# A change to a kernel

A Trainium2 kernel in Tile. Each change is traced through the code before it is run; then its result is given, and at the end why.

## The inputs

From the reference program:

~~~python
kernel_name = 'mk_gnn_preln_d1_gnn_r8_e6f850'
def setup_inputs(seed: int=0):
    np.random.seed(seed)
    _w = jnp.asarray
    def _rec_inputs():
        import jax
        import jax.numpy as jnp
        _gk = jax.random.key(seed)
        x = -0.000202 + 1 * jax.random.normal(jax.random.fold_in(_gk, 1), (12500, 128), jnp.float32)
        _s = jax.random.randint(jax.random.fold_in(_gk, 2), (200000,), 0, 12500, jnp.int32)
        _d = jax.random.randint(jax.random.fold_in(_gk, 3), (200000,), 0, 12500, jnp.int32)
        _loop = jnp.arange(12500, dtype=jnp.int32)
        src = jnp.concatenate([_s, _d, _loop])
        dst = jnp.concatenate([_d, _s, _loop])
        _o = jnp.argsort(dst, stable=True)
        src = src[_o]
        dst = dst[_o]
        edge_attr_20 = -8.62073e-06 + 0.999901 * jax.random.normal(jax.random.fold_in(_gk, 12), (412500, 20), jnp.float32)
        edge_weight = jax.random.uniform(jax.random.fold_in(_gk, 13), (412500,), jnp.float32, 0.0, 0.999999)
        return (x, src, dst, edge_attr_20, edge_weight)
    x, src, dst, edge_attr_20, edge_weight = _rec_inputs()
    def _L0_gnn_setup():
        import jax, jax.numpy as jnp
        import numpy as np
        N_ATOMS = 6250
        N_EDGES = 200000
        N_ATOM_BASIS = 128
        N_RBF = 20
        N_FILTERS = 128
        LOG2 = 0.6931471805599453
        def ssp(x):
            return jax.nn.softplus(x) - LOG2
        key = jax.random.key(seed)
        ks = jax.random.split(key, 16)
        x = jax.random.normal(ks[0], (N_ATOMS, N_ATOM_BASIS), dtype=jnp.float32)
        f_ij = jax.random.normal(ks[1], (N_EDGES, N_RBF), dtype=jnp.float32)
        rcut_ij = jax.random.uniform(ks[2], (N_EDGES,), dtype=jnp.float32)
        idx_i = jnp.sort(jax.random.randint(ks[3], (N_EDGES,), 0, N_ATOMS))
        idx_j = jax.random.randint(ks[4], (N_EDGES,), 0, N_ATOMS)
        s = lambda fi: 1.0 / np.sqrt(fi)
        W_in2f = jax.random.normal(ks[5], (N_ATOM_BASIS, N_FILTERS), dtype=jnp.float32) * s(N_ATOM_BASIS)
        W_f1 = jax.random.normal(ks[6], (N_RBF, N_FILTERS), dtype=jnp.float32) * s(N_RBF)
        b_f1 = jnp.zeros((N_FILTERS,), dtype=jnp.float32)
        W_f2 = jax.random.normal(ks[7], (N_FILTERS, N_FILTERS), dtype=jnp.float32) * s(N_FILTERS)
        b_f2 = jnp.zeros((N_FILTERS,), dtype=jnp.float32)
        W_o1 = jax.random.normal(ks[8], (N_FILTERS, N_ATOM_BASIS), dtype=jnp.float32) * s(N_FILTERS)
        b_o1 = jnp.zeros((N_ATOM_BASIS,), dtype=jnp.float32)
        W_o2 = jax.random.normal(ks[9], (N_ATOM_BASIS, N_ATOM_BASIS), dtype=jnp.float32) * s(N_ATOM_BASIS)
        b_o2 = jnp.zeros((N_ATOM_BASIS,), dtype=jnp.float32)
        return {'x': x, 'f_ij': f_ij, 'rcut_ij': rcut_ij, 'idx_i': idx_i, 'idx_j': idx_j, 'W_in2f': W_in2f, 'W_f1': W_f1, 'b_f1': b_f1, 'W_f2': W_f2, 'b_f2': b_f2, 'W_o1': W_o1, 'b_o1': b_o1, 'W_o2': W_o2, 'b_o2': b_o2}
    _L0_gnn_all = _L0_gnn_setup()
    _L0_gnn_in = {k: v for k, v in _L0_gnn_all.items() if k in ('W_in2f', 'W_f1', 'b_f1', 'W_f2', 'b_f2', 'W_o1', 'b_o1', 'W_o2', 'b_o2')}
    del _L0_gnn_all
    return {'x': x, 'src': src, 'dst': dst, 'edge_attr_20': edge_attr_20, 'edge_weight': edge_weight, 'L0_gnn_W_in2f': _L0_gnn_in['W_in2f'], 'L0_gnn_W_f1': _L0_gnn_in['W_f1'], 'L0_gnn_b_f1': _L0_gnn_in['b_f1'], 'L0_gnn_W_f2': _L0_gnn_in['W_f2'], 'L0_gnn_b_f2': _L0_gnn_in['b_f2'], 'L0_gnn_W_o1': _L0_gnn_in['W_o1'], 'L0_gnn_b_o1': _L0_gnn_in['b_o1'], 'L0_gnn_W_o2': _L0_gnn_in['W_o2'], 'L0_gnn_b_o2': _L0_gnn_in['b_o2']}
~~~

## The kernel

This version passes the check below. Parts that the changes do not touch are left out, as marked.

~~~python
from contextlib import ExitStack
import concourse.bass as bass
import concourse.tile as tile
from concourse import mybir
from concourse.ap import dram_disjoint_views
from concourse.masks import make_identity
from concourse._compat import with_exitstack
F32 = mybir.dt.float32
BF16 = mybir.dt.bfloat16
F16 = mybir.dt.float16
I32 = mybir.dt.int32
AF = mybir.ActivationFunctionType
ALU = mybir.AluOpType
PSUM = bass.MemoryType.PSUM
P = 128
TG = 16
CH = 512
NCHUNK = TG * P // CH
QT = CH // P
# ... lines 20 to 25 left out
WR = 32
UT = 6
BIG = float(1 << 11)
# ... lines 29 to 54 left out
):
    nc = tc.nc
    N, D = x.shape
    NG, _, RBF, _ = f_t.shape
    NT = NG * TG
# ... lines 60 to 62 left out
    parts = next(n for n in range(3, SUMT + 1) if SUMT % n == 0)
    const = ctx.enter_context(tc.tile_pool(name="const", bufs=1))
# ... lines 65 to 67 left out
    assert sum(SEGS) == NG
    NCH = ceil_div(n_edges, CH)
    class Segment:
        def __init__(self, k):
            self.g0 = sum(SEGS[:k])
            self.c0 = self.g0 * NCHUNK
            self.c1 = min((self.g0 + SEGS[k]) * NCHUNK, NCH)
            own = [c * CH * N // n_edges for c in (self.c0, self.c1)]
# ... lines 76 to 83 left out
            self.rows = self.row(NBLK)
            self.table = tc.dram_tile([self.rows, RW], F32, name=f"slots{k}")
            self.views = dram_disjoint_views(self.table[:, :], VIEWS + 1)
            self.clears = []
            self.cleared = self.c0 + (self.c1 - self.c0) // 2 if k == 0 else self.c0
# ... lines 89 to 92 left out
    def sbuf(name, shape, dtype=F32):
        return const.tile(shape, dtype, name=name)
    def spread(t, n):
        return t[:, None, :].to_broadcast([t.shape[0], n, P])
    QN = QT * P
    NQ = ceil_div(N, QN)
    NC = NG * NCHUNK
    NPART = ceil_div(NC, P)
    WP = 3 * WR
    tables = [(0, QN)]
    for q in range(NQ):
        start = max(0, q * QN - NEAR)
        tables.append((start, (q + 1) * QN + NEAR + P - start))
    table_of = []
    for c in range(NC):
        n = c * CH * N // n_edges
        table_of.append(0 if n < QN - NEAR - P else min(n // QN, NQ - 1) + 1)
    ident = sbuf("ident", [P, P])
    eps = sbuf("eps", [P, 1])
    half = sbuf("half", [P, 1])
    win, wf1, wf2, wo1, wo2 = (sbuf(n, [P, P]) for n in ("win", "wf1", "wf2", "wo1", "wo2"))
    bf1, nbf1, bo1 = (sbuf(n, [P, 1]) for n in ("bf1", "nbf1", "bo1"))
    bf2, bo2 = (sbuf(n, [P, P]) for n in ("bf2", "bo2"))
    before = sbuf("before", [P, P])
    spare = sbuf("spare", [P, 1])
    prow = sbuf("prow", [WP, 1])
    ones = sbuf("ones", [P, 1])
# ... lines 120 to 130 stand in the diff
    h3 = tc.dram_tile([NTILE * P, 3 * P], BF16, name="h3")
    h3_t = [tc.dram_tile([r, 3 * P], BF16, name=f"h3_{i}") for i, (_, r) in enumerate(tables)]
    rel_d = tc.dram_tile([NC, CH], BF16, name="rel_d")
    sums = tc.dram_tile([SUMT * P, P], F32, name="sums")
    segs = [Segment(k) for k in range(len(SEGS))]
    ln = ctx.enter_context(tc.tile_pool(name="ln", bufs=2))
    state = ctx.enter_context(tc.tile_pool(name="state", bufs=1))
    early_room = state.tile([P, NTILE * P], F32, name="early_room", tag="agg")
    parts_c = [(c0, min(P, NC - c0)) for c0 in range(0, NC, P)]
# ... lines 140 to 143 left out
    heads = [slice(0, FIRST), slice(FIRST, NC)]
    shifts = [sbuf(f"shift{i}", [1, h.stop - h.start], I32) for i, h in enumerate(heads)]
# ... lines 146 to 148 left out
    base, last_w, strays, kept_in = (early_row(k) for k in range(1, 5))
    def load_x(q):
        n = min(QT, NTILE - q * QT)
        full = min(n, N // P - q * QT)
        xb = ln.tile([P, QT, P], F32, name="xb")
        if full < n:
            nc.vector.memset(xb[:, full:n, :], 0.0)
            nc.sync.dma_start(xb[:N % P, full, :], x[q * QN + full * P:N, :])
        if full:
            nc.sync.dma_start(xb[:, :full, :], x[q * QN:q * QN + full * P, :]
                              .rearrange("(c p) f -> p c f", p=P))
        return xb
# ... lines 161 to 175 stand in the diff
        nc.vector.tensor_scalar(kept_in[:, h], strays[:, h], 0.0, None, op0=ALU.max)
        nc.vector.tensor_tensor(kept_in[:, h], kept_in[:, h], last_w[:, h], op=ALU.min)
        nc.vector.tensor_copy(shifts[i], kept_in[:, h])
        nc.vector.tensor_tensor(strays[:, h], strays[:, h], kept_in[:, h], op=ALU.not_equal)
        nc.vector.tensor_reduce(bad[:, NFLAG - 1 - i:NFLAG - i], strays[:, h],
                                axis=mybir.AxisListType.X, op=ALU.max)
    def part_load(k):
        c0, n = parts_c[k]
        nc.sync.dma_start(dc[k][:n, :], dst_c[c0:c0 + n, :])
    def relative(k):
        n = parts_c[k][1]
        d0 = ln.tile([P, 1], F32, name="d0")
        nc.vector.tensor_copy(d0[:n, :], dc[k][:n, 0:1])
        nc.vector.tensor_scalar(rel[:n, k, :], dc[k][:n, :], d0[:n, :], None, op0=ALU.subtract)
    def rel_store(k):
        c0, n = parts_c[k]
        nc.sync.dma_start(rel_d[c0:c0 + n, :], rel[:n, k, :])
    def ranges(psum):
        ends = ln.tile([P, 2, NPART], F32, name="ends", bufs=1)
        for i, op in enumerate((ALU.max, ALU.min)):
            for k in range(NPART):
                nc.vector.tensor_reduce(ends[:, i, k:k + 1], rel[:, k, :],
                                        axis=mybir.AxisListType.X, op=op)
                yield
        nc.vector.tensor_scalar(ends[:, 0, :], ends[:, 0, :], float(WR), None, op0=ALU.is_ge)
        nc.vector.tensor_scalar(ends[:, 1, :], ends[:, 1, :], 0.0, None, op0=ALU.is_lt)
        worst = ln.tile([P, 1], F32, name="worst_rel", bufs=1)
        nc.vector.tensor_reduce(worst, ends, axis=mybir.AxisListType.XY, op=ALU.max)
        nbad = psum.tile([P, QT, P], F32, name="nbad", tag="acc")[:1, 0, :1]
        nc.tensor.matmul(nbad, worst, ones, start=True, stop=True)
        nc.vector.tensor_copy(bad[:, NFLAG - 3:NFLAG - 2], nbad)
    def constants():
        early[0] = load_x(0)
        part_load(0)
        first_load(0)
        nc.sync.dma_start(win, w_in2f)
        for j in range(NCHUNK):
            nc.sync.dma_start(wf1[32 * j:32 * j + RBF, :], w_f1)
        nc.scalar.preload_act_table_set("natural_log_exp_and_others")
        nc.scalar.dma_start(bf1, b_f1[:, None])
# ... lines 216 to 222 stand in the diff
                       allow_small_or_imprecise_dtypes=True)
        nc.gpsimd.memset(after, 1.0)
        nc.gpsimd.affine_select(out=after, in_=after, compare_op=ALU.is_ge, fill=0.0, base=-1,
                                pattern=[[1, P]], channel_multiplier=-1)
        nc.gpsimd.memset(zero, 0.0)
        nc.gpsimd.memset(before, 1.0)
        nc.gpsimd.affine_select(out=before, in_=before, compare_op=ALU.is_ge, fill=0.0, base=-1,
# ... lines 230 to 243 stand in the diff
        nc.vector.tensor_copy(prow, prow_i)
        nc.vector.scalar_tensor_tensor(after, ident, BIG, after, op0=ALU.mult, op1=ALU.add)
# ... lines 246 to 262 stand in the diff
        nc.sync.dma_start(bo1, b_o1[:, None])
        nc.sync.dma_start(bo2, b_o2[None, :].to_broadcast([P, P]))
    early = {}
    def make_h(q, psum):
        n = min(QT, NTILE - q * QT)
        xb = early.pop(q, None)
        if xb is None:
            xb = load_x(q)
            for _ in range(3):
                yield
        st = ln.tile([P, QT, 6], F32, name="st")
        mv = ln.tile([P, QT, 2], F32, name="mv")
# ... lines 275 to 277 left out
        rs = ln.tile([P, QT], F32, name="rs")
        nc.scalar.activation(rs[:, :n], mv[:, :n, 1], AF.Ln, bias=eps)
        nc.scalar.activation(rs[:, :n], rs[:, :n], AF.Exp, scale=-0.5)
        yield
        ve = ln.tile([P, QT], F32, name="ve")
        nc.vector.tensor_scalar(ve[:, :n], mv[:, :n, 1], EPS, -0.5, op0=ALU.add, op1=ALU.mult)
        r2 = ln.tile([P, QT], F32, name="r2")
# ... lines 285 to 291 left out
        yield
        xps = psum.tile([P, QT, P], F32, name="xps", tag="acc")
        for i in range(n):
            nc.tensor.transpose(xps[:, i, :], xb[:, i, :], ident)
        xT = ln.tile([P, QT, P], F32, name="xT")
        nc.scalar.activation(xT[:, :n, :], xps[:, :n, :], AF.Relu)
        yield
        hps = psum.tile([P, QT, P], F32, name="hps", tag="acc")
        for i in range(n):
            nc.tensor.matmul(hps[:, i, :], xT[:, i, :], win, start=True, stop=True)
        hb = ln.tile([P, QT, 3, P], BF16, name="hb")
        nc.scalar.activation(hb[:, :n, 0, :], hps[:, :n, :], AF.Copy)
        yield
        left = ln.tile([P, QT, P], F32, name="left")
        nc.vector.tensor_sub(left[:, :n, :], hps[:, :n, :], hb[:, :n, 0, :])
        nc.scalar.activation(hb[:, :n, 1, :], left[:, :n, :], AF.Copy)
        yield
        nc.vector.tensor_sub(hb[:, :n, 2, :], left[:, :n, :], hb[:, :n, 1, :])
        for (b, rows), table in zip(tables, h3_t):
            lo = max(0, b - q * QN) // P
            hi = min(n, (b + rows - q * QN) // P)
            if lo < hi:
# ... lines 314 to 317 left out
                if b + rows == QN:
                    yield
            if q == NQ - 1:
                for r in range(NTILE * P - b, rows, P):
# ... lines 322 to 326 left out
        yield
    def softplus_parts(a, r, z, bias):
        nc.scalar.activation(a, z, AF.Abs, bias=bias)
        nc.scalar.activation(r, z, AF.Relu, bias=bias)
# ... lines 331 to 333 left out
    def softplus_logs(a):
        nc.scalar.activation(a, a, AF.Exp, scale=-1.0)
        nc.scalar.activation(a, a, AF.Ln, bias=half, scale=0.5)
    def finish(t0, n, sT, quad, psum):
        n0 = t0 * P
        full = min(n, N // P - t0)
        rest = N - n0 - full * P if full < n else 0
        xo = quad.tile([P, QT, P], F32, name="xo", bufs=6)
        pieces = []
        if full:
            pieces.append((P, slice(0, full), slice(n0, n0 + full * P)))
        if rest:
            pieces.append((rest, slice(full, n), slice(n0 + full * P, N)))
        for p, cs, rows in pieces:
            nc.sync.dma_start(xo[:p, cs, :], x[rows, :].rearrange("(c p) f -> p c f", p=p))
        yield
        z = psum.tile([P, 2, CH], F32, name="z_out", tag="z")[:, 0, :n * P]
        nc.tensor.matmul(z, wo1, sT, start=True, stop=True)
        a_n = quad.tile([P, 2, CH], F32, name="a_out", tag="a", bufs=2)[:, 0, :n * P]
        r_n = quad.tile([P, 2, CH], F32, name="r_out", tag="r", bufs=3)[:, 0, :n * P]
        softplus_parts(a_n, r_n, z, bo1)
        softplus_logs(a_n)
        yield
        nc.vector.tensor_add(r_n, r_n, a_n)
        for p, cs, rows in pieces:
            xi = xo[:p, cs, :]
            nc.vector.tensor_add(xi, xi, spread(bo2[:p, :], xi.shape[1]))
        yield
        v = psum.tile([P, QT, P], F32, name="v_out", tag="v", bufs=3)
        for i in range(n):
            nc.tensor.matmul(v[:, i, :], r_n[:, i * P:(i + 1) * P], wo2, start=True, stop=True)
        yield
        for p, cs, rows in pieces:
            xi = xo[:p, cs, :]
            nc.vector.tensor_add(xi, xi, v[:p, cs, :])
        yield
        for p, cs, rows in pieces:
            nc.sync.dma_start(out[rows, :].rearrange("(c p) f -> p c f", p=p), xo[:p, cs, :])
    def anyway(edge, quad, psum):
        none = edge.tile([P, SUMT // parts * P], F32, name="none", bufs=1)
        nc.vector.memset(none, 0.0)
        rows = sums[:, :].rearrange("(p a c) f -> a p (c f)", p=P, a=parts)
        for a in range(parts):
            nc.sync.dma_start(rows[a], none)
        with tc.For_i(0, NG, 1) as g:
            f = edge.tile([P, CH], F32, name="f")
            for j in range(NCHUNK):
# ... lines 381 to 383 left out
            for name, t in (("src", src_t), ("dst", dst_t)):
                e = edge.tile([P, TG], I32, name=name)
                nc.sync.dma_start(e, t[:, bass.ds(g * TG, TG)])
                ends.append(e)
# ... lines 388 to 391 left out
            a = edge.tile([P, NCHUNK, CH], F32, name="a")
            r = edge.tile([P, NCHUNK, CH], F32, name="r")
            for c in range(NCHUNK):
                z = psum.tile([P, 2, CH], F32, name="z")[:, 0, :]
# ... lines 396 to 402 left out
            for t in range(TG):
                c, i = divmod(t, QT)
                nodes = psum.tile([P, P], F32, name="nodes")
                nc.tensor.transpose(nodes, src[:, t:t + 1].to_broadcast([P, P]), ident)
                same = quad.tile([P, P], F32, name="same")
# ... lines 408 to 413 left out
                one = slice(t, t + 1)
# ... lines 415 to 423 left out
                v = psum.tile([P, P], F32, name="v", bufs=3)
# ... lines 425 to 431 left out
                acc = psum.tile([P, P], F32, name="acc")
# ... lines 433 to 438 left out
        for t0 in range(0, NTILE, QT):
# ... lines 440 to 442 left out
            tps = psum.tile([P, QT, P], F32, name="t_out", tag="nodes")
# ... lines 444 to 447 left out
            for _ in finish(t0, n, sT[:, :n, :].rearrange("p c f -> p (c f)"), quad, psum):
                pass
    with tc.tile_pool(name="edge", bufs=2) as edge, tc.tile_pool(
        name="quad", bufs=3
    ) as quad, tc.tile_pool(name="psum", bufs=1, space=PSUM) as psum, tc.tile_pool(name="state_ps", bufs=1, space=PSUM) as state_ps:
        NB = 2
        SB = 8
# ... lines 455 to 459 left out
        def clear(seg):
            todo = []
            def put(b, e, low):
# ... lines 463 to 465 left out
                for q in range(0, 2 * (e - b), P):
                    n = min(P, 2 * (e - b) - q)
                    for r in range(low, half - low, ZN * ZR):
                        w = min(ZN * ZR, half - low - r)
                        todo.append((
                            v[q:q + n, r * RW:(r + w) * RW].rearrange("r (k f) -> r k f", f=ZR * RW),
                            zero[:n, None, :].to_broadcast([n, w // ZR, ZR * RW])))
# ... lines 473 to 476 left out
            for b in range(full, NBLK):
# ... lines 478 to 480 left out
                for r in range(2):
                    r0 = seg.row(b) + r * half + low
                    todo.append((seg.views[VIEWS][r0:r0 + n * ZR, :]
                                 .rearrange("(q c) f -> q (c f)", c=ZR), zero[:n, :]))
            return todo
        class Group:
            def __init__(self, g):
                self.g = g
                self.seg = next(s for s in segs if s.g0 * NCHUNK <= g * NCHUNK < s.c1)
                self.n = min(NCHUNK, NCH - g * NCHUNK)
                if g % NB == 0:
                    f = edge.tile([P, NB, CH], F32, name="f")
                    for j in range(NCHUNK):
# ... lines 494 to 498 left out
                if i % SB == 0:
                    w = min(SB, ceil_div(self.seg.c1, NCHUNK) - g) * TG
                    cols = slice(g * TG, g * TG + w)
# ... lines 502 to 507 left out
                self.at = slice(i % SB * TG, (i % SB + 1) * TG)
                if g == 0:
                    rel_store(0)
                self.rel = edge.tile([WP, NCHUNK, CH], BF16, name="rel", bufs=4)
                nc.sync.dma_start(self.rel, rel_d[g * NCHUNK:(g + 1) * NCHUNK, :][None, :, :]
                                  .to_broadcast([WP, NCHUNK, CH]))
# ... lines 514 to 516 left out
            def rows(self, c):
                k = self.g * NCHUNK + c
                t = table_of[k]
                i = int(k >= FIRST)
                at = k - heads[i].start
                self.near[c] = edge.tile([WP, P], BF16, name="near", bufs=8)
                start = nc.sync.value_load(shifts[i][0:1, at:at + 1], min_val=0,
                                           max_val=tables[t][1] - WR)
                nc.sync.dma_start(self.near[c], h3_t[t][bass.ds(start, WR), :]
                                  .rearrange("r (k f) -> (r k) f", f=P))
            def columns(self):
                if len(self.cols) == 3:
                    w, src_i, _ = self.cols
                    part = edge.tile([P, SB * TG], I32, name="part")
                    nc.vector.tensor_scalar(part[:, :w], src_i[:, :w], 7, None,
                                            op0=ALU.logical_shift_right)
                    blk = edge.tile([P, SB * TG], F32, name="blk")
                    nc.vector.tensor_copy(blk[:, :w], part[:, :w])
                    nc.vector.tensor_scalar(src_i[:, :w], src_i[:, :w], P - 1, None,
                                            op0=ALU.bitwise_and)
                    place = edge.tile([P, SB * TG], F32, name="place")
                    nc.vector.tensor_copy(place[:, :w], src_i[:, :w])
                    seg = self.seg
                    row = edge.tile([P, 2, SB * TG], F32, name="row_of")
                    for i in range(2):
                        r = row[:, i, :w]
                        nc.vector.tensor_scalar(r, blk[:, :w], float(i - seg.b0), 0.0,
                                                op0=ALU.add, op1=ALU.max)
                        nc.vector.tensor_scalar(r, r, float(seg.b1 - seg.b0), float(P),
                                                op0=ALU.min, op1=ALU.mult)
                        nc.vector.scalar_tensor_tensor(r, blk[:, :w], float(seg.T * P), r,
                                                       op0=ALU.mult, op1=ALU.add)
                    row_t = row[:, :, :w].rearrange("p i (c t) -> p i c t", t=QT)
                    start = edge.tile([P, SB * TG], F32, name="start")
                    start_t = start[:, :w].rearrange("p (c t) -> p c t", t=QT)
                    nc.vector.tensor_copy(start_t[:, :, 0], row_t[:, 0, :, 0])
                    nc.vector.tensor_add(start_t[:, :, 1:3], row_t[:, 0, :, 1:3],
                                         row_t[:, 1, :, 1:3])
                    for t, half in ((1, -1.0), (2, 0.0)):
                        nc.vector.tensor_scalar(start_t[:, :, t], start_t[:, :, t], 0.5,
                                                seg.T * P / 2 + half, op0=ALU.mult, op1=ALU.add)
                    nc.vector.tensor_scalar(start_t[:, :, 3], row_t[:, 1, :, 3],
                                            seg.T * P - 1.0, None, op0=ALU.add)
                    self.cols += [blk, place, start]
                self.rcut, self.blk, self.place, self.start = (t[:, self.at] for t in self.cols[2:])
            def hidden(self, c):
                z = psum.tile([P, 2, CH], F32, name="z")
                for k in range(2):
                    rows = slice(32 * (c + k), 32 * (c + k) + RBF)
                    nc.tensor.matmul(z[:, k, :], wf1[rows, :], self.f[rows, :],
                                     start=True, stop=True)
                a = quad.tile([P, 2, CH], F32, name="a", bufs=2)
                nc.scalar.activation(a, z, AF.Abs, bias=bf1)
                nc.scalar.activation(a, a, AF.Exp, scale=-1.0)
                self.pair[c] = z, a
            def hidden_log(self, c):
                _, a = self.pair[c]
                nc.scalar.activation(a, a, AF.Ln, bias=half, scale=0.5)
            def hidden_end(self, c):
                z, a = self.pair[c]
                r = quad.tile([P, 2, CH], F32, name="r")
                nc.vector.scalar_tensor_tensor(r, z, nbf1, a, op0=ALU.max, op1=ALU.add)
                self.pair[c] = r
            def blocks(self, c):
                inb = quad.tile([P, QT, NBLK], F16, name="inb")
                nc.vector.tensor_tensor(
                    inb, count_ps[:, None, :NBLK].to_broadcast([P, QT, NBLK]),
                    self.blk[:, c * QT:(c + 1) * QT, None].to_broadcast([P, QT, NBLK]),
                    op=ALU.is_equal)
                self.inb[c] = inb.rearrange("p t b -> p (t b)")
            def rank(self, c):
                seg = self.seg
                if c == 0:
                    self.top = edge.tile([P, TG], F32, name="top")
                    self.slot = edge.tile([P, TG], I32, name="slot", bufs=4)
                k = self.g * NCHUNK + c
                if k > seg.c0:
                    self.pass_on()
                if k == seg.cleared and k > seg.c0:
                    used = self.used()
                    self.limit(6 * len(segs), ALU.is_gt, seg.low, used[:, :, :NBLK - 1])
                    self.limit(6 * len(segs) + 1, ALU.is_gt, seg.low_last, used[:, :, NBLK - 1:])
                nc.tensor.matmul(free, after, self.inb[c], start=k == seg.c0, stop=False,
                                 skip_group_check=True)
                kept["inb"] = self.inb[c]
            def rank_end(self, c):
                nc.vector.tensor_reduce(self.top[:, c * QT:(c + 1) * QT], free_v,
                                        axis=mybir.AxisListType.X, op=ALU.max)
                seg = self.seg
                if self.g * NCHUNK + c == seg.c1 - 1:
                    self.pass_on()
                    i = 6 * segs.index(seg)
                    used = self.used()
                    self.limit(i, ALU.is_lt, seg.low, used[:, :, :NBLK - 1])
                    self.limit(i + 1, ALU.is_lt, seg.low_last, used[:, :, NBLK - 1:])
                    both = used.rearrange("p (r t) b -> p r t b", t=2)
                    nc.vector.tensor_add(both[:, :, 0, :], both[:, :, 0, :], both[:, :, 1, :])
                    for b0, b1 in ((0, seg.b0), (seg.b0, seg.b1), (seg.b1, NBLK)):
                        i += 1
# ... lines 616 to 629 stand in the diff
                                 skip_group_check=True)
            def used(self):
                used = state.tile([1, QT, NBLK], F32, name="used")
                nc.vector.tensor_copy(used.rearrange("p t b -> p (t b)"), free[0:1, :])
                return used
            def limit(self, k, op, bound, used):
# ... lines 636 to 638 left out
                nc.vector.tensor_scalar(bad[:, k:k + 1], ext, float(bound), None, op0=op)
            def window(self, c):
                at = quad.tile([WP, CH], BF16, name="at")
                nc.vector.tensor_tensor(at, prow_ps.to_broadcast([WP, CH]), self.rel[:, c, :],
                                        op=ALU.is_equal)
                self.at_w = at
# ... lines 645 to 653 stand in the diff
            def value(self, c, v):
                r = self.pair[c // 2 * 2][:, c % 2, :]
                for i in range(QT):
                    nc.tensor.matmul(v[:, i, :], r[:, i * P:(i + 1) * P], wf2,
                                     start=False, stop=True, skip_group_check=True)
                return v
            def pick(self, c, at, ps):
                near = self.near.pop(c)
                for i in range(QT):
                    nc.tensor.matmul(ps[:, i, :], at[:, i * P:(i + 1) * P], near,
                                     start=i == 0, stop=i == QT - 1, skip_group_check=True)
            def picked(self, c, ps):
                hg = quad.tile([P, QT, P], F32, name="hg", bufs=2)
# ... lines 667 to 671 left out
            def message(self, c, v, hg):
                if c % 2 == 0:
                    kept["o"] = quad.tile([P, 2 * QT, RW], F32, name="o", bufs=4)
# ... lines 675 to 679 left out
                for i in range(QT):
                    j = c * QT + i
                    put = nc.gpsimd.indirect_dma_start(
                        out=views[j % VIEWS],
                        out_offset=bass.IndirectOffsetOnAxis(ap=self.slot[:, j:j + 1], axis=0),
# ... lines 685 to 687 left out
                    if i == 0 and self.g * NCHUNK + c == self.seg.cleared:
# ... lines 689 to 694 left out
        class Collect:
            def __init__(self, seg):
                self.seg = seg
                self.units = []
                b = 0
                while b < NBLK:
                    T = seg.tiles(b)
                    n = next(n for n in (4, 2, 1) if n == 1 or n * T <= UT and b % n == 0
# ... lines 703 to 705 left out
                    self.units += [(b, n, t0, t1 - t0) for t0, t1 in zip(cuts, cuts[1:])]
                    b += n
                self.m, self.to, self.acc, self.done, self.kept = {}, {}, {}, [], []
            def load(self, u):
                if u >= len(self.units):
                    return
                b, nb, t0, nt = self.units[u]
                T, r = self.seg.tiles(b), self.seg.row(b)
                m = edge.tile([P, UT, RW], F32, name="m", bufs=5)
# ... lines 715 to 720 left out
            def compare(self, u):
                _, nb, _, nt = self.units[u]
                n = nb * nt
                to = edge.tile([P, UT, P], F32, name="to", bufs=3)
                nc.vector.tensor_tensor(to[:, :n, :], count_ps[:, None, :].to_broadcast([P, n, P]),
                                        self.m[u][:, :n, P:].to_broadcast([P, n, P]),
                                        op=ALU.is_equal)
                self.to[u] = to
            def add(self, u):
                b0, nb, t0, nt = self.units[u]
                m, to = self.m.pop(u), self.to.pop(u)
                for j in range(nb * nt):
                    b, t = b0 + j // nt, t0 + j % nt
                    i = b % QT
                    if i == 0 and t == 0:
                        self.acc[b // QT] = psum.tile([P, QT, P], F32, name="acc")
                    nc.tensor.matmul(self.acc[b // QT][:, i, :], m[:, j, :P], to[:, j, :],
                                     start=t == 0, stop=t == self.seg.tiles(b) - 1)
                    if t == self.seg.tiles(b) - 1 and (i == QT - 1 or b == NBLK - 1):
                        self.done.append(b)
                        owed.append(self)
            def ends(self, u):
                b0, nb, t0, nt = self.units[u]
                b = b0 + nb - 1
                return t0 + nt == self.seg.tiles(b) and (b % QT == QT - 1 or b == NBLK - 1)
            def keep(self):
                for b in self.done:
# ... lines 748 to 750 left out
                        kept["agg"] = state.tile([P, NBLK, P], F32, name="agg")
                    sums_b = kept["agg"][:, b0:b + 1, :]
                    if self.seg is segs[0]:
                        nc.scalar.activation(sums_b, acc[:, :b + 1 - b0, :], AF.Copy)
                    else:
                        nc.vector.tensor_add(sums_b, sums_b, acc[:, :b + 1 - b0, :])
# ... lines 757 to 793 stand in the diff
            for c in owed:
                c.keep()
            owed.clear()
            if has(k + 1):
                g, c = of(k + 1)
                vs[k + 1] = g.value(c, bs.pop(k + 1))
                ps = psum.tile([P, QT, P], F32, name="picked", tag="v", bufs=3)
                g.pick(c, ats.pop(k + 1), ps)
            if has(k + 2):
                bs[k + 2] = of(k + 2)[0].bias(of(k + 2)[1])
            if has(k + 1):
# ... lines 805 to 830 stand in the diff
        AHEAD = 3
        clears = [(seg, d) for seg in segs for d in clear(seg)]
        due = [seg.cleared - 20 if seg is segs[0] else seg.c0 - 10 for seg in segs]
        todo = [sum(seg is s for s, _ in clears) for seg in segs]
        t0, i = 0, 0
        while i < len(segs):
            j = max(range(i, len(segs)), key=lambda j: sum(todo[i:j + 1]) / (due[j] - t0))
            n = sum(todo[i:j + 1])
            for m in range(n):
                zeros.setdefault(t0 + m * (due[j] - t0) // n, []).append(clears.pop(0))
            t0, i = due[j], j + 1
        at = [seg.c1 + 9 for seg in segs[:-1]]
        work = [sum(seg.tiles(b) for b in range(NBLK)) for seg in segs[:-1]]
        end = NCH + 6
        rate = {}
        while len(rate) < len(at):
            n = len(at) - len(rate)
            j = max(range(n), key=lambda j: sum(work[j:n]) / (end - at[j]))
            for i in range(j, n):
                rate[i] = sum(work[j:n]) / (end - at[j])
            end = at[j]
        pos = 0.0
        todo = []
        for i, c in enumerate(collects[:-1]):
            for u, (_, nb, _, nt) in enumerate(c.units):
                pos = max(pos, at[i])
                todo.append((int(pos), c, u))
                pos += nb * nt / rate[i]
        i, k = 0, todo[0][0]
        units[k] = [todo[0][1:]]
        while i < len(todo):
            k += 1
            while i < len(todo) and todo[i][0] < k:
                if i + 1 < len(todo):
                    units.setdefault(k, []).append(todo[i + 1][1:])
                else:
                    units.setdefault(k, [])
                i += 1
                if todo[i - 1][1].ends(todo[i - 1][2]):
                    break
        def rest():
# ... lines 872 to 879 stand in the diff
                if k + 1 < NPART:
                    part_load(k + 1)
                yield
                yield
                rel_store(k)
                for _ in range(4):
                    yield
            yield from ranges(psum)
        def side():
            h = []
            for i in range(1000):
                if i % 9 == 0 and 2 + i // 9 < NQ:
                    h.append(make_h(2 + i // 9, psum))
                if i == 5:
                    h.append(rest())
                for m in list(h):
                    if next(m, 1):
                        h.remove(m)
                if not h and i > 5:
                    return
                yield
        with tc.manual_schedule():
            constants()
            nc.scalar.activation(count_ps, places, AF.Copy)
# ... lines 904 to 917 stand in the diff
                for c, u in now:
                    if u == 0:
# ... lines 920 to 933 stand in the diff
            worst = state.tile([1, 1], F32, name="worst")
            nc.vector.tensor_reduce(worst, bad, axis=mybir.AxisListType.X, op=ALU.max)
            nc.vector.tensor_copy(flag, worst)
            last = collects[-1]
            outs = []
            for b in range(0, NBLK, QT):
                n = min(QT, NBLK - b)
                sT = kept["agg"][:, b:b + n, :].rearrange("p c f -> p (c f)")
                outs.append(finish(b, n, sT, quad, psum))
            def go(q):
                if 0 <= q < NQ:
                    next(outs[q], None)
# ... lines 946 to 950 left out
            for u in range(len(last.units)):
                last.load(u + AHEAD)
                if u + 1 < len(last.units):
# ... lines 954 to 973 left out
    with tc.If(missed > 0):
        with tc.tile_pool(name="any_e", bufs=2) as edge, tc.tile_pool(
            name="any_q", bufs=2
        ) as quad, tc.tile_pool(name="any_ps", bufs=1, space=PSUM) as psum:
            anyway(edge, quad, psum)
_WEIGHTS = ["W_in2f", "W_f1", "b_f1", "W_f2", "b_f2", "W_o1", "b_o1", "W_o2", "b_o2"]
def kernel(**inputs):
    import numpy as np
    import concourse.bacc as bacc
    from concourse.bass_utils import run_bass_kernel_spmd
# ... lines 984 to 988 left out
    def padded(a, spread=0):
        more = np.arange(pad, dtype=a.dtype) * spread % x.shape[0]
# ... lines 991 to 995 left out
    f_t = f_t.reshape(-1, NCHUNK, CH, n_rbf).transpose(0, 1, 3, 2)
# ... lines 997 to 1007 left out
    args = [
        nc.dram_tensor(f"in_{k}", a.shape, mybir.dt.from_np(a.dtype), kind="ExternalInput").ap()
        for k, a in arrays.items()
    ]
    args.append(nc.dram_tensor("out_0", x.shape, F32, kind="ExternalOutput").ap())
# ... lines 1013 to 1016 left out
~~~

## The check

Each version is built for the chip and then run in the instruction-level simulator with its race detector on. The run must end, and the outputs must be finite and agree with the reference within bounds. A version can fail by a data race, a semaphore race, a deadlock, NaN or inf, wrong values, a read of memory that it has not written, or a refusal by the build. The simulator fills memory that was never written with NaN and refuses most reads of bytes that still belong to an earlier tile. Tile gives a tile its slot at its first write; tiles of one tag take their slots in the order in which the code first writes them, while other ready work may be reordered; a deadlock over slots is found when the kernel is built.

## Change 1, to the kernel above

~~~diff
--- before.py
+++ after.py
@@ -120,11 +120,9 @@
     flag = sbuf("flag", [1, 1], I32)
     after = sbuf("after", [P, P], F16)
     rest_of = sbuf("rest_of", [P, P], F16)
-    ones_b = sbuf("ones_b", [P, P], BF16)
     turn = sbuf("turn", [P, NCHUNK, QT])
     places = sbuf("places", [P, P])
     bf12 = sbuf("bf12", [P, P])
-    bf2_p = sbuf("bf2_p", [3, P], BF16)
     zero = sbuf("zero", [P, ZR * RW])
     bad = sbuf("bad", [1, NFLAG])
     none = sbuf("none", [P, 3 * P], BF16)
@@ -161,15 +159,16 @@
     def first_load(i):
         h = heads[i]
         nc.sync.dma_start(first[:, h], dst_c[h, 0:1].rearrange("c o -> o c"))
-    def bounds(i):
+    def bounds(i, engine):
         h = heads[i]
         c0 = h.start
         while c0 < h.stop:
             t = table_of[c0]
             c1 = next((c for c in range(c0, h.stop) if table_of[c] != t), h.stop)
-            nc.gpsimd.memset(base[:, c0:c1], float(tables[t][0]))
-            nc.gpsimd.memset(last_w[:, c0:c1], float(tables[t][1] - WR))
+            engine.memset(base[:, c0:c1], float(tables[t][0]))
+            engine.memset(last_w[:, c0:c1], float(tables[t][1] - WR))
             c0 = c1
+            yield
     def shift(i):
         h = heads[i]
         nc.vector.tensor_sub(strays[:, h], first[:, h], base[:, h])
@@ -216,7 +215,8 @@
         nc.scalar.dma_start(wf2, w_f2)
         nc.scalar.dma_start(bf2, b_f2[None, :].to_broadcast([P, P]))
         make_identity(nc, ident)
-        bounds(0)
+        for _ in bounds(0, nc.gpsimd):
+            pass
         prow_i = early_room[:WP, rows_at + 5 * NC:rows_at + 5 * NC + 1].bitcast(I32)
         nc.gpsimd.iota(prow_i, pattern=[[0, 1]], base=0, channel_multiplier=43)
         nc.gpsimd.iota(places, pattern=[[1, P]], base=0, channel_multiplier=0,
@@ -230,14 +230,12 @@
                                 pattern=[[-1, P]], channel_multiplier=1)
         nc.gpsimd.iota(spare, pattern=[[1, 1]], base=N, channel_multiplier=1,
                        allow_small_or_imprecise_dtypes=True)
-        bounds(1)
         nc.vector.memset(eps, EPS)
         nc.vector.memset(half, 0.5)
         nc.vector.memset(bad, 0.0)
         nc.vector.memset(rel[:, NPART - 1, :], 0.0)
         nc.vector.memset(ones, 1.0)
         nc.vector.memset(none, 0.0)
-        nc.vector.memset(ones_b, 1.0)
         for t in range(QT):
             nc.vector.memset(turn[:, :, t:t + 1], -1.0 if t % 2 else 1.0)
         nc.vector.tensor_scalar(prow_i, prow_i, 7, None, op0=ALU.logical_shift_right)
@@ -246,17 +244,9 @@
         nc.vector.tensor_scalar(rest_of, after, -1.0, 1.0, op0=ALU.mult, op1=ALU.add)
     def biases(psum):
         nc.vector.tensor_scalar(nbf1, bf1, -1.0, None, op0=ALU.mult)
-        left = ln.tile([1, P], F32, name="bf2_left", bufs=1)
         b12 = psum.tile([P, QT, P], F32, name="b12", tag="acc")[:, 0, :]
         nc.tensor.matmul(b12, bf1.to_broadcast([P, P]), wf2, start=True, stop=True)
         nc.vector.tensor_add(bf12, b12, bf2)
-        nc.vector.tensor_copy(left, bf12[0:1, :])
-        for k in range(3):
-            part = ln.tile([1, P], BF16, name="bf2_part", bufs=3)
-            nc.vector.tensor_copy(part, left)
-            if k < 2:
-                nc.vector.tensor_sub(left, left, part)
-            nc.sync.dma_start(bf2_p[k:k + 1, :], part)
     def late_loads():
         nc.sync.dma_start(wo1, w_o1)
         nc.sync.dma_start(wo2, w_o2)
@@ -616,14 +606,14 @@
                         if b0 < b1:
                             self.limit(i + 1, ALU.is_gt, seg.tiles(b0) * P // 2,
                                        both[:, :, 0, b0:b1])
-                if c == self.n - 1:
-                    w = self.n * QT
-                    top = self.top[:, :w]
+                if c == self.n - 1 or self.g == 0:
+                    w = slice(c * QT if self.g == 0 else 0, (c + 1) * QT)
+                    top = self.top[:, w]
                     nc.vector.scalar_tensor_tensor(top, top, -BIG,
-                                                   turn.rearrange("p c t -> p (c t)")[:, :w],
+                                                   turn.rearrange("p c t -> p (c t)")[:, w],
                                                    op0=ALU.add, op1=ALU.mult)
-                    nc.vector.tensor_add(top, top, self.start[:, :w])
-                    nc.vector.tensor_scalar(self.slot[:, :w], top, 0.0, float(seg.rows - 1),
+                    nc.vector.tensor_add(top, top, self.start[:, w])
+                    nc.vector.tensor_scalar(self.slot[:, w], top, 0.0, float(seg.rows - 1),
                                             op0=ALU.max, op1=ALU.min)
             def pass_on(self):
                 nc.tensor.matmul(free, rest_of, kept["inb"], start=False, stop=False,
@@ -645,9 +635,9 @@
             def bias(self, c):
                 v = psum.tile([P, QT, P], F32, name="v", bufs=3)
                 if self.g * NCHUNK + c < 2:
-                    nc.tensor.matmul(v.rearrange("p t f -> p (t f)"), ones_b[:3, :],
-                                     spread(bf2_p, QT), start=True, stop=False,
-                                     skip_group_check=True)
+                    nc.tensor.matmul(v.rearrange("p t f -> p (t f)"),
+                                     ones[0:1, :].to_broadcast([1, P]), spread(bf12[0:1, :], QT),
+                                     start=True, stop=False, skip_group_check=True)
                 else:
                     nc.scalar.activation(v, spread(bf12, QT), AF.Copy)
                 return v
@@ -757,37 +747,54 @@
                     self.kept.append((b0, b + 1 - b0, sums_b.rearrange("p c f -> p (c f)")))
                 self.done = []
         groups = {}
+        NEXT = table_of.index(1) - 1
         LG, LW, LR, LZ = 12, 6, 6, 4
         def of(k):
             return groups[k // NCHUNK], k % NCHUNK
         hgs, ats, vs, bs = {}, {}, {}, {}
         summed = []
         owed = []
+        made = {}
+        def part(name, upto, make):
+            for j in range(made.get(name, -1) + 1, min(upto, NCH - 1) + 1):
+                make(*of(j))
+                made[name] = j
+        def pairs(make):
+            return lambda g, c: None if c % 2 else make(g, c)
+        def rows(g, c):
+            g.rows(c)
+        def blocks(g, c):
+            if c == 0:
+                g.columns()
+            g.blocks(c)
+        def hidden(g, c):
+            g.hidden(c)
+        def hidden_log(g, c):
+            g.hidden_log(c)
+        def hidden_end(g, c):
+            g.hidden_end(c)
+        def window(g, c):
+            g.window(c)
+            ats[g.g * NCHUNK + c] = g.at_w
+        def group(j):
+            if j not in groups and j < NG:
+                groups[j] = Group(j)
+        def ranks(j):
+            if 0 <= j < NCH:
+                g, c = of(j)
+                g.rank(c)
+                yield
+                g.rank_end(c)
         def step(k, units=()):
             def has(j):
                 return 0 <= j < NCH
-            j = k + LG
-            if has(j) and j % NCHUNK == 0:
-                groups[j // NCHUNK] = Group(j // NCHUNK)
-            if has(k + LW):
-                g, c = of(k + LW)
-                g.rows(c)
+            group((k + LG) // NCHUNK)
+            part("rows", min(k + LW, 2 * k + 3, NEXT if k < NEXT - 3 else NCH), rows)
             for c, u in units:
                 c.load(u + AHEAD)
-            j = k + LR + 1
-            if has(j):
-                g, c = of(j)
-                if c == 0:
-                    g.columns()
-                g.blocks(c)
-            j = k + LZ - 2
-            if has(j) and j % 2 == 0:
-                g, c = of(j)
-                g.hidden_end(c)
-            if has(k + 2):
-                g, c = of(k + 2)
-                g.window(c)
-                ats[k + 2] = g.at_w
+            part("blocks", min(k + LR + 1, 2 * k + 2), blocks)
+            part("end", min(k + LZ - 2, made.get("log", -1)), pairs(hidden_end))
+            part("window", k + 2 if k > 0 else k + 1, window)
             if has(k):
                 g, c = of(k)
                 g.message(c, vs.pop(k), hgs.pop(k))
@@ -805,26 +812,20 @@
                 hgs[k + 1] = g.picked(c, ps)
             for c, u in units:
                 c.compare(u)
-            j = k + LR
-            if has(j):
-                g, c = of(j)
-                g.rank(c)
-            j = k + LZ
-            if has(j) and j % 2 == 0:
-                g, c = of(j)
-                g.hidden(c)
-            j = k + LZ - 1
-            if has(j) and j % 2 == 0:
-                g, c = of(j)
-                g.hidden_log(c)
+            upto = max(made["rank"], min(k + LR, 2 * k + 1))
+            ready = [ranks(j) for j in range(made["rank"] + 1, upto + 1)]
+            made["rank"] = upto
+            for r in ready[:1]:
+                next(r, None)
+            part("hidden", k + LZ, pairs(hidden))
+            part("log", k + LZ - 1, pairs(hidden_log))
             for c, u in units:
                 if summed:
                     summed[0].add(summed[1])
                 summed[:] = c, u
-            j = k + LR
-            if has(j):
-                g, c = of(j)
-                g.rank_end(c)
+            for r in ready:
+                for _ in r:
+                    pass
         zeros = {}
         units = {}
         collects = [Collect(seg) for seg in segs]
@@ -872,8 +873,7 @@
             first_load(1)
             part_load(1)
             late_loads()
-            for _ in range(3):
-                yield
+            yield from bounds(1, nc.vector)
             shift(1)
             for k in range(1, NPART):
                 relative(k)
@@ -904,14 +904,29 @@
             nc.scalar.activation(prow_ps, prow, AF.Copy)
             h = [make_h(q, psum) for q in range(2)]
             next(h[0])
+            next(h[0])
             relative(0)
             shift(0)
+            group(0)
+            early[1] = load_x(1)
             next(h[0])
+            part("hidden", 0, hidden)
+            part("blocks", 0, blocks)
             next(h[0])
+            ready = ranks(0)
+            next(ready)
+            next(h[0])
+            part("log", 0, hidden_log)
+            next(ready, None)
+            made["rank"] = 0
+            next(h[0])
+            part("rows", 1, rows)
+            biases(psum)
+            part("end", 0, hidden_end)
+            bs[0] = groups[0].bias(0)
+            group(1)
             aside = side()
-            start = {-9: (1, 0), -7: (2, 0), -6: (0, 1), -5: (1, 1)}
-            start |= {k: (0, 1) for k in range(-4, 1)}
-            for k in range(-LG, max(NCH, max(units) + 1)):
+            for k in range(-1, max(NCH, max(units) + 1)):
                 for seg, d in zeros.get(k, ()):
                     seg.clears.append(nc.sync.dma_start(*d).ins.name)
                 now = units.get(k, ())
@@ -920,14 +935,9 @@
                         for i in range(AHEAD):
                             c.load(i)
                 step(k, now)
-                if k == -LG:
-                    early[1] = load_x(1)
-                for m, n in zip(h, start.get(k, (0, 0))):
-                    for _ in range(n):
-                        next(m, None)
-                if k == -6:
-                    biases(psum)
-                if k >= 0:
+                for m in h:
+                    next(m, None)
+                if k > NEXT - 3:
                     next(aside, None)
             summed[0].add(summed[1])
             summed[0].keep()
~~~

### Trace

1. The diff, hunk by hunk.
- Lines 120-130: `ones_b` and `bf2_p` (const pool, BF16) are removed.
- `bounds(i, engine)` becomes a generator; its memsets write `base` and `last_w` inside `early_room`.
- `constants`: `bounds(0)` is drained on GpSimd; `bounds(1)` and the `ones_b` memset go.
- `biases`: the three-part bf16 split and its DMAs to `bf2_p` go; `b12` (tag "acc") and `bf12` stay.
- `rank_end`: group 0 writes `self.slot` one chunk at a time.
- `bias`: chunks 0 and 1 seed `v` with an fp32 matmul of `ones[0:1]` and `bf12[0:1]`.
- `step`: rebuilt on `part`, with catch-up limits, `NEXT`, `group` and `ranks`. It touches tags near (8 slots), inb, at, r (3), a (2) and z (1, PSUM).
- `rest`: `bounds(1, nc.vector)` replaces three yields.
- Prologue: reordered; the loop starts at k = -1; `aside` runs only for k > NEXT-3.

2. Constants. NCHUNK = 4, QT = 4, QN = 512, n_edges = 412500, NCH = 806. The node of chunk c is n = c·512·12500//412500, about 15.5·c. Table 0 serves n < 384 - NEAR. NEAR and FIRST lie in left-out lines, so NEXT has no exact value; it is at most 24.

3. When is table 0 stored? Yields of `make_h(0)` with `xb` taken from `early`: Y1 after Ln/Exp, Y2 at line 292, Y3 after `xT`, Y4 after `hb[:, :n, 0, :]`, Y5 after `hb[:, :n, 1, :]`, and Y6 at `if b + rows == QN: yield`, after the table-0 store.
The old schedule agrees with this count. It made 3 calls in the prologue, 1 at k=-9 and 2 at k=-7, which is 6, and `rows(0)` came in step -6 (k+LW = 0). So six calls reach the table-0 store, and lines 275-277 and 285-291 hold no further yield that matters.

4. The new prologue counted. Two `next(h[0])` come before `relative(0)`, one after `early[1] = load_x(1)`, one after `part("blocks", 0, blocks)`, one after `next(ready)`, and one after `made["rank"] = 0`. The total is 6. The sixth call stores `h3_t[0]`, and `part("rows", 1, rows)` follows it. Chunks 0 and 1 read table 0 after its write.

5. Table 1 covers rows from max(0, -NEAR) = 0 up to 512+NEAR+128, so it needs q=0 and q=1. The q=0 share is stored by call 7, after step -1. `h[1]` starts after step -1 with `early[1]` present: Y1..Y5 fall after steps -1..3, and the stores come on call 6, after step 4. Table 0 gives `hi = 0` for q=1, so there is no extra yield.
Rows limit: `min(k+6, 2k+3, NEXT if k < NEXT-3 else NCH)`, its NEXT term left aside, gives 1, 3, 5, 7, 9, 10, 11 for k=-1..5. Chunk NEXT+1 is the first on table 1. It needs k ≥ NEXT-3, so the read follows the store whenever NEXT ≥ 8. For NEAR=128, n<256 ends at c=16 and NEXT=16. NEXT ≥ 8 holds for NEAR up to 259.

6. Slots of `near` (8) at the jump. At k=NEXT-3 the limit rises to NEXT+3. Step k-1 picked chunk k = NEXT-3, so chunks NEXT-2..NEXT+3 are live, six in all. Early on, step 3 holds at most chunks 4..9, again six. Both fit in 8.

7. Do second-head `shifts[1]` and table 2 arrive in time? `aside` is first advanced after step NEXT-2. `rest` starts at i=5, after step NEXT+3, and `shift(1)` follows one yield per table run in the head, about 25 (NQ = 25). That puts it near k = NEXT+28. `rows(k+6)` reads `shifts[1]` from chunk FIRST, so FIRST must exceed about NEXT+34. FIRST is left out, so this cannot be settled from the printed lines.
`make_h(2)` starts at i=0 and needs 3+6 calls, ending near k=NEXT+6. Table 2 begins at n ≥ 512, c=33 or 34, which is read at k≈28; for NEXT=16, 22 comes before 28. Later tables are produced every 9 steps and consumed every 33.
`rel_store(1)` falls near NEXT+31, and group 32 is built at k=116. `rel_store(6)` falls about 30 steps later, well before chunk 768.

8. `early_room` shares tag "agg" with `kept["agg"]` at one slot. Its last use is `ranges`, near k = NEXT+75, about 90. The first `keep` comes after `seg.c1 + 9` of segment 0. SEGS is left out. Under the old timing `ranges` ended near k=55, so the shift is some 35 steps.

9. The hidden chain on the single z slot. The prologue runs hidden(0), log(0), end(0).
- Step -1: end up to min(1, 0) does nothing; hidden up to 3 makes pair 2; log up to 2 logs pair 2.
- Step 0: end up to 2 ends pair 2 before hidden(4).
- Step 1: end up to min(3, 3) does nothing; log(4) runs.
- Step 2: end(4) runs, then hidden(6).
Each z is released by its `hidden_end` before the next `hidden` in program order. For r (3 slots), end(4) takes the third, and `value` has finished pair 0 in step 0. Chunk 805 is the last, and pair 804 covers it.

10. blocks and ranks. Blocks go up to 0, 2, 4, 6, 8, 10, 12, 13 for k=-1..6; ranks go up to 0, 1, 3, 5, 7, 9, 11, 12. `inb[j]` is read by `rank(j)` and by `pass_on` inside rank(j+1).
At step 1, blocks 3 and 4 are written while 1 and 2 are live. inb3 takes the slot of inb0, released by rank(1) in step 0. inb4 needs the slot of inb1, whose last reader is `pass_on` in rank(2), issued later in step 1 on TensorE. `quad` has `bufs=3` and `inb = quad.tile([P, QT, NBLK], F16, name="inb")` does not override it, so four tiles contend for three slots.

11. Is that a cycle or only a stall? The old code held inb j-1, j and j+1, exactly three. Now `blocks(4)` on VectorE waits for the PE matmul `pass_on` of rank(2). All of this sits under `tc.manual_schedule()`, so program order is kept on each queue.
Ahead of rank(2) in the PE queue in step 1 are `value(2)` and `pick(2, ats.pop(2))`. Window limits: step -1 makes 0, step 0 makes 1, and step 1 makes up to k+2 = 3, so `window(2)` is issued in step 1, after `part("blocks", ...)`, on VectorE. The Trainium skill, "PSUM — Partial Sum Buffer", states that the VectorE queue is strict FIFO and that matmuls start and complete in program order.
The chain is: blocks(4) waits for rank(2)'s `pass_on`; that matmul is behind `pick(2)`; `pick(2)` reads `at` from window(2); window(2) is behind blocks(4). The cycle is closed.
Step 0 is safe: inb0, inb1 and inb2 fill three slots.

12. Remaining hunks. The seed matmul is fp32 × fp32 with K=1, N=512 fp32, one bank, and broadcast APs of the kind `biases` and the old `bias` already use. `ones` is memset in `constants` and `bf12` is written before `bias(0)`. Step -1 calls `bias(1)`, and `bs[0]` comes from the prologue. The v slot of chunk 2 is seeded by ScalarE with `start=False`; it rotates onto a bank written earlier, with the same allocation order value/picked/bias as before. The per-chunk `slot` slices for group 0 cover columns 0..15, and `message(0)` follows `rank_end(0)`. `base` and `last_w` for head 1 are written before `shift(1)`.

13. Forecast. The inb slot cycle at step 1 holds on every schedule that keeps program order, and a deadlock over slots is found at build, before any run-time fault. The open timing questions on FIRST and tag "agg" rank below it. The version is expected to fail by deadlock.

Verdict before the run: it deadlocks (chance of passing: 14 in 100).

### Result

The version deadlocked.

~~~text
DeadlockException: Deadlock detected!
Tile inb_486 (needed by I-487, InstTensorTensor from kernel.py::572) is waiting for a slot of tag 'inb' (without tag= or offset=, a tile's tag is its name) of pool 'quad' (bufs=3); all of that tag's slots are held by inb_400, inb_402, inb_484.
Tile f_684 (needed by I-685, InstDMACopy from kernel.py::484) is waiting for a slot of tag 'f' (without tag= or offset=, a tile's tag is its name) of pool 'edge' (bufs=2); all of that tag's slots are held by f_226, f_327.
If the tiles on a line above must be live at the same time, raise bufs= for their tag or give some of them another tag.
  line 1023, in kernel: with tile.TileContext(nc) as tc:
~~~

## Trying a fix

Steps 10 and 11 found this fault: inb_486 is chunk 4's tile, and inb_400, inb_402 and inb_484 are chunks 1 to 3. f_684 waits downstream on hidden(6). Blocks must stop at 2k+1, the rank limit, which needs no fourth slot.

~~~diff
--- before.py
+++ after.py
@@ -793,5 +793,5 @@
             for c, u in units:
                 c.load(u + AHEAD)
-            part("blocks", min(k + LR + 1, 2 * k + 2), blocks)
+            part("blocks", min(k + LR + 1, 2 * k + 1), blocks)
             part("end", min(k + LZ - 2, made.get("log", -1)), pairs(hidden_end))
             part("window", k + 2 if k > 0 else k + 1, window)
~~~

Before step k ranks reach 2k-1, so only chunks 2k-1, 2k and 2k+1 hold inb slots during the catch-up: three for three. From k=6 the limit is k+7 as before, also three. Every rank still finds its blocks, since its limit is never higher. No space is added. The later start of `aside` remains a risk: `shift(1)` against the unprinted FIRST, and tags acc and agg against the first collect. Chance of passing: 72 in 100.

The patched version deadlocked.

~~~text
DeadlockException: Deadlock detected!
Tile nbad_5851 (needed by I-5852, InstMatmult from kernel.py::204) is waiting for a slot of tag 'acc' of pool 'psum' (bufs=1); all of that tag's slots are held by hps_5788.
If the tiles on a line above must be live at the same time, raise bufs= for their tag or give some of them another tag.
  line 1023, in kernel: with tile.TileContext(nc) as tc:
~~~

### A second try, on top of the first

The inb fault is gone; the message names another that it hid, in tag acc with one slot. `make_h` started at side count 9m allocates hps on its seventh call, at 9m+6, and releases it at 9m+7, when `left` is made. `rest` joined at count 5, so it runs ahead of these later generators in each round. Its nbad needs acc free, and at 9m+7 the reader of hps_5788 is still behind it in program order. Before nbad come 6*6 yields for parts 1 to 6 and 14 in `ranges`. The change replaced three yields by `bounds(1, nc.vector)`, likely 24 since FIRST is unprinted: 5+24+50 = 79 = 9*8+7. With three it was 58 = 9*6+4. One yield before nbad moves it to 80, and leaves `shift(1)` in place.

~~~diff
--- before.py
+++ after.py
@@ -201,4 +201,5 @@
         worst = ln.tile([P, 1], F32, name="worst_rel", bufs=1)
         nc.vector.tensor_reduce(worst, ends, axis=mybir.AxisListType.XY, op=ALU.max)
+        yield
         nbad = psum.tile([P, QT, P], F32, name="nbad", tag="acc")[:1, 0, :1]
         nc.tensor.matmul(nbad, worst, ones, start=True, stop=True)
~~~

At count 80 the older `make_h` has read hps in the previous round, and the next xps comes only at 86. The matmul and its copy stay in one call, so acc is freed at once. Tag acc must also be free of `make_h` before the first collect: the last one ends at count 206, about NEXT-2 steps later than before, and SEGS is unprinted. `shift(1)` must precede chunk FIRST. These two are the remaining risks. Chance of passing: 77 in 100.

The patched version passed the check.

The pass confirms that both slot waits are gone; the patched version was not run on a chip. The patch cures them for the check. The limit `2 * k + 1` gives up some early block lead, and the added `yield` fits this kernel's counts only: another yield count in `rest` can bring the collision back. The 24 was a guess, as the line that sets `FIRST` is left out; the refusal at `nbad` fits it, where 25 would have put `nbad` at count 80, outside the gap. Count 206 is that of the last `make_h`'s last instructions; the generator itself returns at 207.

## Why change 1 failed

Two rules decide the case, both from the pools in the code. `inb` has `bufs=3`, and a tile lives until `pass_on` in the next chunk's `rank` has read it. The earlier kernel wrote one block per step, one ahead of the rank, so three were live.

The second fault was hidden by the first. Tag "acc" has one slot in `psum`, shared by generators that `side` interleaves. `make_h` holds it across a `yield`, between `hps` and `left`, and the change let `rest` write `nbad` in that gap. The `tensor_sub` that makes `left` and frees the slot is then queued on VectorE behind the copy of `nbad` into `bad`, and that copy waits for the matmul that waits for the slot. Nothing in `side` keeps `nbad` out of the gap; the earlier kernel's three yields in `rest` happened to let it miss.

On a chip. The build stops while the instructions are being ordered, so no program exists and nothing reaches a chip.

The trace in hindsight. Steps 10 and 11 decided the first fault, and the block and rank limits in step 10 recount correctly. Step 11 assumed that `tc.manual_schedule()` keeps program order per queue; the deadlocks are consistent with that.

The trace missed the second fault. Step 7 saw that `bounds(1, nc.vector)` yields about 25 times in place of three, but used the count only to date `shift(1)` and the `rel_store` calls. Step 8 dated `ranges` for tag "agg" and did not ask which `make_h` held tag "acc" when `nbad` was written.

Steps 2, 3, 5, 7 and 8 rested on left-out lines (`NEAR`, `FIRST`, `SEGS`, yields of `make_h`, what lies in `early_room`). The patched version keeps `NEXT`, the rows limit and `yield from bounds(1, nc.vector)`, so the doubts on `shifts[1]` and tag "agg" did not fail the check there.

To carry over. When a change adds catch-up limits that let one pipeline stage write several tiles per step, count the live tiles of that tag at each early step, up to each tile's last reader, against `bufs`. If the count exceeds `bufs`, check whether the releasing instruction depends on work queued behind the waiting write. When a change alters how often an interleaved generator yields, recount which generator holds each shared slot at every later allocation.
